# A change to a kernel

A Trainium2 kernel in Tile for eight cores. Each change is traced through the code before it is run; then its result is given, and at the end why.

## The inputs

From the reference program:

~~~python
kernel_name = 'mk_adj_preln_d2_adj_r2_fb5e5c'
~~~

The reference program's inputs, by name, type and shape, before any split over the cores:

~~~text
x: bfloat16 [128, 64, 256]
adj: bfloat16 [64, 64]
L0_gnn_Wq: bfloat16 [256, 256]
L0_gnn_Wk: bfloat16 [256, 256]
L0_gnn_Wv: bfloat16 [256, 256]
L1_gnn_w3_w: bfloat16 [256, 512]
L1_gnn_w3_b: bfloat16 [256]
L1_gnn_u3_w: bfloat16 [256, 256]
L1_gnn_u3_b: bfloat16 [256]
L1_gnn_w4_w: bfloat16 [256, 512]
L1_gnn_w4_b: bfloat16 [256]
L1_gnn_w5_w: bfloat16 [256, 512]
L1_gnn_w5_b: bfloat16 [256]
L1_gnn_u5_w: bfloat16 [256, 256]
L1_gnn_u5_b: bfloat16 [256]
~~~

## The kernel

This version passes the check below.

~~~python
import concourse.bass as bass
from concourse import mybir
from concourse.libnrt import PhysicalAddress, logical_to_physical_core_id
from concourse.masks import make_identity
from concourse.replica_groups import get_dma_mask_from_physical
AF = mybir.ActivationFunctionType
OP = mybir.AluOpType
BF = mybir.dt.bfloat16
F32 = mybir.dt.float32
PE, ACT, DVE, POOL = "PE", "ACT", "DVE", "POOL"
NG = 4
ARMS = 512
def input_shard_spec():
    return {"x": (("core_a", "core_b", "hbm"), None, None)}
class Plan:
    LAT = {PE: 0.24, ACT: 0.22, DVE: 0.16, POOL: 0.15}
    def __init__(self, banks):
        self.ops, self.banks = [], banks
    def op(self, eng, dur, fn, deps=(), acq=None, rel=(), ready=0.0, bonus=0.0, alt=None):
        o = dict(i=len(self.ops), eng=eng, dur=dur, fn=fn, alt=alt, deps=[d for d in deps if d is not None],
                 acq=acq, rel=rel, ready=ready, bonus=bonus, tail=0.0)
        self.ops.append(o)
        return o
    def run(self):
        succ = {o["i"]: [] for o in self.ops}
        for o in self.ops:
            for d in o["deps"]:
                succ[d["i"]].append(o)
        for o in reversed(self.ops):
            o["tail"] = o["dur"] + max([s["tail"] + self.LAT[o["eng"]] for s in succ[o["i"]]], default=0.0)
        free = dict(self.banks)
        engt = {e: 0.0 for e in (PE, ACT, DVE, POOL)}
        todo, done, releases, t = list(self.ops), {}, [], 0.0
        order = []
        while todo:
            progress = False
            for r in [r for r in releases if r[0] <= t]:
                free[r[1]] += 1
                releases.remove(r)
            for e in engt:
                if engt[e] > t + 1e-9:
                    continue
                best = None
                for o in todo:
                    if (o["eng"] != e and not (o["alt"] and o["alt"][0] == e)) or o["ready"] > t:
                        continue
                    if any(d["i"] not in done or done[d["i"]] + (self.LAT[d["eng"]] if d["eng"] != e else (0.0 if e == PE else 0.06)) > t + 1e-9 for d in o["deps"]):
                        continue
                    if o["acq"] and free[o["acq"]] <= 0:
                        continue
                    p = o["tail"] + o["bonus"]
                    if best is None or p > best[0]:
                        best = (p, o)
                if best:
                    o = best[1]
                    todo.remove(o)
                    order.append(o)
                    if o["eng"] != e:
                        o["eng"], o["dur"], o["fn"] = o["alt"]
                    o["start"] = t
                    done[o["i"]] = t + o["dur"]
                    engt[e] = t + o["dur"]
                    if o["acq"]:
                        free[o["acq"]] -= 1
                    for tag in o["rel"]:
                        releases.append((t + o["dur"] + 0.1, tag))
                    progress = True
            if not progress:
                t += 0.01
                assert t < 1000, "plan is stuck"
        self.end = max(done.values())
        return order
def kernel(tc, ins, outs):
    nc = tc.nc
    out = outs[0]
    pools = [
        tc.tile_pool(name="const", bufs=1),
        tc.tile_pool(name="work", bufs=8),
        tc.tile_pool(name="psum", bufs=8, space=bass.MemoryType.PSUM),
    ]
    cst, wk, ps = [p.__enter__() for p in pools]
    groups = [list(range(8))]
    x_rows = ins["x"][:, :, :].flatten_outer_dims().rearrange("(g j p) d -> g p j d", g=NG, p=128)
    xt = [cst.tile([128, 2, 256], BF, name=f"x{g}") for g in range(NG)]
    adjb = cst.tile([128, 128], BF, name="adjb")
    bias_n = cst.tile([128, 5, 2], BF, name="bias_n")
    def wtile(name, cols):
        return cst.tile([128, 2, cols], BF, name="n_" + name)
    def load_w(t, name, eng):
        eng.dma_start(out=t[:], in_=ins[name][:, :].rearrange("(o p) i -> p o i", p=128))
    wq, wkk, wv = wtile("wq", 256), wtile("wk", 256), wtile("wv", 256)
    w4, w3, w5 = wtile("w4", 512), wtile("w3", 512), wtile("w5", 512)
    u3, u5 = wtile("u3", 256), wtile("u5", 256)
    ident = cst.tile([128, 128], BF, name="ident")
    nident = cst.tile([128, 128], BF, name="nident")
    ones = cst.tile([128, 1], BF, name="ones")
    mhalf = cst.tile([128, 2], F32, name="mhalf")
    br = cst.tile([128, 2], F32, name="br")
    bz = cst.tile([128, 2], F32, name="bz")
    bh = cst.tile([128, 2], F32, name="bh")
    x1 = [cst.tile([128, 2, 256], BF, name=f"x1_{g}") for g in range(NG)]
    res = [cst.tile([128, 2, 256], BF, name=f"res{g}") for g in range(NG)]
    recv = cst.tile([128, NG, 7, 2, 256], BF, name="recv")
    nc.vector.memset(adjb[:], 0.0)
    nc.sync.dma_start(out=xt[0][:], in_=x_rows[0])
    load_w(wq, "L0_gnn_Wq", nc.scalar)
    load_w(wkk, "L0_gnn_Wk", nc.scalar)
    nc.sync.dma_start(out=xt[1][:], in_=x_rows[1])
    load_w(wv, "L0_gnn_Wv", nc.sync)
    for b in range(2):
        nc.sync.dma_start(out=adjb[b * 64:(b + 1) * 64, b * 64:(b + 1) * 64], in_=ins["adj"][:, :])
    load_w(w4, "L1_gnn_w4_w", nc.sync)
    load_w(u3, "L1_gnn_u3_w", nc.sync)
    nc.sync.dma_start(out=xt[2][:], in_=x_rows[2])
    load_w(w3, "L1_gnn_w3_w", nc.sync)
    load_w(w5, "L1_gnn_w5_w", nc.sync)
    load_w(u5, "L1_gnn_u5_w", nc.sync)
    nc.sync.dma_start(out=xt[3][:], in_=x_rows[3])
    for k, nm in enumerate(["w4_b", "w3_b", "u3_b", "w5_b", "u5_b"]):
        nc.sync.dma_start(out=bias_n[:, k, :], in_=ins["L1_gnn_" + nm][:].rearrange("(o p) -> p o", p=128))
    make_identity(nc, ident[:])
    nc.vector.memset(ones[:], 1.0)
    nc.vector.memset(mhalf[:], -0.5)
    pl = Plan({"f": 6, "b": 2})
    T = {}
    def acopy(o, i):
        nc.scalar.activation(o, i, AF.Copy)
    def vcopy(o, i):
        nc.vector.tensor_copy(o, i)
    def psum(key, shape, dt=F32, tag="f"):
        T[key] = ps.tile(shape, dt, name="p_" + key.split(".")[0], tag=tag, bufs={"f": 6, "b": 2}[tag])
        return T[key]
    def work(key, shape, dt=BF, bufs=8):
        T[key] = wk.tile(shape, dt, name="w_" + key.split(".")[0], bufs=bufs)
        return T[key]
    def evac(key, pkey, dep, B):
        return pl.op(ACT, 0.478, lambda: acopy(work(key, [128, 2, 256])[:], T[pkey][:]), [dep], rel=["f"],
                     alt=(DVE, 0.6, lambda: vcopy(work(key, [128, 2, 256])[:], T[pkey][:])), **B)
    BIG = 100.0
    def f_nid():
        nc.vector.tensor_scalar(out=nident[:], in0=ident[:], scalar1=-1.0, scalar2=None, op0=OP.mult)
    o_nid = pl.op(DVE, 0.1, f_nid, ready=3.0)
    def f_bias():
        for o_, k1, k2 in ((br, 0, 2), (bz, 1, 2), (bh, 3, 4)):
            nc.gpsimd.tensor_tensor(out=o_[:], in0=bias_n[:, k1, :], in1=bias_n[:, k2, :], op=OP.add)
    o_bias = pl.op(POOL, 0.45, f_bias, ready=11.0, bonus=-20)
    def f_m():
        pm = psum("m", [128, 2, 256])
        for dk in range(2):
            for ek in range(2):
                nc.tensor.matmul(pm[:, dk, :], wq[:, ek, dk * 128:(dk + 1) * 128], wkk[:, ek, :],
                                 start=(ek == 0), stop=(ek == 1))
    mq = cst.tile([128, 2, 256], BF, name="mq")
    o_m = pl.op(ACT, 0.478, lambda: acopy(mq[:], T["m"][:]), [pl.op(PE, 0.85, f_m, ready=3.0, acq="f", bonus=BIG)], rel=["f"], bonus=BIG)
    def prep(name, terms, ready, bonus, deps=()):
        dst = cst.tile([128, 2, 256], BF, name="t_" + name)
        def f():
            p = psum(name, [128, 2, 256])
            for ki in range(2):
                for ot in range(2):
                    for n, (t, off, idn) in enumerate(terms):
                        nc.tensor.matmul(p[:, ki, ot * 128:(ot + 1) * 128],
                                         t[:, ot, off + ki * 128: off + (ki + 1) * 128], idn[:],
                                         start=(n == 0), stop=(n == len(terms) - 1))
        a = pl.op(PE, 0.107 * 4 * len(terms), f, ready=ready, acq="f", bonus=bonus, deps=deps)
        b = pl.op(ACT, 0.478, lambda: acopy(dst[:], T[name][:]), [a], rel=["f"], bonus=bonus)
        return dst, b
    wvt, o_wv = prep("wv", [(wv, 0, ident)], 3.5, BIG)
    adjt = cst.tile([128, 128], BF, name="adjt")
    def f_adj():
        p = psum("adj", [128, 128], BF, "b")
        nc.tensor.transpose(p[:], adjb[:], ident[:])
    o_adj = pl.op(DVE, 0.131, lambda: vcopy(adjt[:], T["adj"][:]), [pl.op(PE, 0.107, f_adj, ready=4.5, acq="b")], rel=["b"])
    w4t, o_w4 = prep("w4", [(w4, 0, ident), (w4, 256, ident)], 5.0, 20)
    u3t, o_u3 = prep("u3", [(u3, 0, ident)], 5.5, 20)
    w34t, o_w34 = prep("w34", [(w3, 0, ident), (w3, 256, ident), (w4, 0, nident), (w4, 256, nident)], 7.0, 10, [o_nid])
    w5t, o_w5 = prep("w5", [(w5, 0, ident), (w5, 256, ident)], 7.7, 10)
    u5t, o_u5 = prep("u5", [(u5, 0, ident)], 8.0, 10)
    def layernorm_relu(g, src, nm, deps, ready=0.0, bonus=0.0):
        k = f"{nm}{g}"
        def f1():
            s6 = work("s6." + k, [128, 2, 6], F32)
            mv = work("mv." + k, [128, 2, 2], F32)
            for j in range(2):
                nc.vector.bn_stats(out=s6[:, j, :], in_=src[:, j, :])
            for j in range(2):
                nc.vector.bn_aggr(out=mv[:, j, :], in_=s6[:, j, :])
        def f2():
            mv = T["mv." + k]
            ve = work("ve." + k, [128, 2], F32)
            rstd = work("rstd." + k, [128, 2], F32)
            nm_ = work("nm." + k, [128, 2], F32)
            nb = work("nb." + k, [128, 2], F32)
            nc.gpsimd.tensor_scalar(out=ve[:], in0=mv[:, :, 1], scalar1=1e-5, scalar2=None, op0=OP.add)
            nc.gpsimd.tensor_scalar(out=nm_[:], in0=mv[:, :, 0], scalar1=-1.0, scalar2=None, op0=OP.mult)
            nc.gpsimd.tensor_tensor(out=rstd[:], in0=ve[:], in1=mhalf[:], op=OP.pow)
            nc.gpsimd.tensor_tensor(out=nb[:], in0=nm_[:], in1=rstd[:], op=OP.mult)
        def f3():
            h = work("hrow." + k, [128, 2, 256], bufs=12)
            for j in range(2):
                nc.scalar.activation(h[:, j, :], src[:, j, :], AF.Relu, bias=T["nb." + k][:, j:j + 1], scale=T["rstd." + k][:, j:j + 1])
        def f4():
            p = psum("tc." + k, [128, 2, 256], BF, "b")
            h = T["hrow." + k]
            for dk in range(2):
                for j in range(2):
                    nc.tensor.transpose(p[:, dk, j * 128:(j + 1) * 128], h[:, j, dk * 128:(dk + 1) * 128], ident[:])
        def f5():
            vcopy(work("hT." + k, [128, 2, 256], bufs=12)[:], T["tc." + k][:])
        o1 = pl.op(DVE, 0.88, f1, deps, ready=ready, bonus=bonus)
        o2 = pl.op(POOL, 1.25, f2, [o1], bonus=bonus)
        o3 = pl.op(ACT, 0.99, f3, [o2], bonus=bonus)
        o4 = pl.op(PE, 0.28, f4, [o3], acq="b", bonus=bonus)
        o5 = pl.op(DVE, 0.331, f5, [o4], rel=["b"], bonus=bonus)
        return "hrow." + k, "hT." + k, o3, o5
    def group(g, bonus):
        B = dict(bonus=bonus)
        _, h0k, _, o_h0T = layernorm_relu(g, xt[g], "a", [], ready=[2.7, 3.5, 6.5, 8.5][g], bonus=bonus)
        def f_t():
            p, hT = psum(f"t.{g}", [128, 2, 256]), T[h0k]
            for ot in range(2):
                for k in range(2):
                    nc.tensor.matmul(p[:, ot, :], mq[:, k, ot * 128:(ot + 1) * 128], hT[:, k, :], start=(k == 0), stop=(k == 1))
        a = pl.op(PE, 0.54, f_t, [o_h0T, o_m], acq="f", **B)
        o_t = evac(f"tT.{g}", f"t.{g}", a, B)
        def f_v():
            p, hT = psum(f"v.{g}", [128, 2, 256]), T[h0k]
            for j in range(2):
                for k in range(2):
                    nc.tensor.matmul(p[:, j, :], hT[:, k, j * 128:(j + 1) * 128], wvt[:, k, :], start=(k == 0), stop=(k == 1))
        a = pl.op(PE, 0.54, f_v, [o_h0T, o_wv], acq="f", **B)
        o_v = evac(f"vv.{g}", f"v.{g}", a, B)
        def f_r():
            p, hT, tT = psum(f"r.{g}", [128, 2, 128]), T[h0k], T[f"tT.{g}"]
            for j in range(2):
                for k in range(2):
                    nc.tensor.matmul(p[:, j, :], hT[:, k, j * 128:(j + 1) * 128], tT[:, k, j * 128:(j + 1) * 128], start=(k == 0), stop=(k == 1))
        a = pl.op(PE, 0.28, f_r, [o_t], acq="f", **B)
        def f_mask():
            nc.vector.tensor_tensor(out=work(f"rel.{g}", [128, 2, 128])[:], in0=T[f"r.{g}"][:],
                                    in1=adjb[:].unsqueeze(1).broadcast_to([128, 2, 128]), op=OP.mult)
        o_rel = pl.op(DVE, 0.335, f_mask, [a], rel=["f"], **B)
        def f_sq():
            nc.vector.tensor_tensor(out=work(f"sq.{g}", [128, 2, 128])[:], in0=T[f"rel.{g}"][:], in1=T[f"rel.{g}"][:], op=OP.mult)
        o_sq = pl.op(DVE, 0.2, f_sq, [o_rel], **B)
        def f_n():
            p = psum(f"n.{g}", [128, 2])
            for j in range(2):
                nc.tensor.matmul(p[:, j:j + 1], T[f"sq.{g}"][:, j, :], ones[:], start=True, stop=True)
        a = pl.op(PE, 0.07, f_n, [o_sq], acq="f", **B)
        a = pl.op(DVE, 0.07, lambda: vcopy(work(f"n2.{g}", [128, 2], F32)[:], T[f"n.{g}"][:]), [a], rel=["f"], **B)
        def f_rn():
            nc.gpsimd.tensor_tensor(out=work(f"rn.{g}", [128, 2], F32)[:], in0=T[f"n2.{g}"][:], in1=mhalf[:], op=OP.pow)
        o_rn = pl.op(POOL, 0.67, f_rn, [a], **B)
        def f_o():
            p = psum(f"o.{g}", [128, 2, 256])
            for j in range(2):
                nc.tensor.matmul(p[:, j, :], T[f"rel.{g}"][:, j, :], T[f"vv.{g}"][:, j, :], start=True, stop=True)
        a = pl.op(PE, 0.27, f_o, [o_rel, o_v], acq="f", **B)
        def f_x1():
            for j in range(2):
                nc.vector.scalar_tensor_tensor(out=x1[g][:, j, :], in0=T[f"o.{g}"][:, j, :], scalar=T[f"rn.{g}"][:, j:j + 1],
                                               in1=xt[g][:, j, :], op0=OP.mult, op1=OP.add)
        o_x1 = pl.op(DVE, 0.8, f_x1, [a, o_rn], rel=["f"], **B)
        hk, hTk, o_h, o_hT = layernorm_relu(g, x1[g], "b", [o_x1], bonus=bonus)
        for t in range(3):
            hk, hTk, o_h, o_hT = step(g, t, hk, hTk, o_h, o_hT, B)
    def lin(p, w, rk, first, last):
        r = T[rk]
        for ot in range(2):
            for k in range(2):
                nc.tensor.matmul(p[:, ot, :], w[:, k, ot * 128:(ot + 1) * 128], r[:, k, :],
                                 start=(first and ot == 0 and k == 0), stop=(last and k == 1), skip_group_check=True)
    def gate(key, pkey, func, b):
        o_ = work(key, [128, 2, 256])
        for ot in range(2):
            nc.scalar.activation(o_[:, ot, :], T[pkey][:, ot, :], func, bias=b[:, ot:ot + 1])
    def step(g, t, hk, hTk, o_h, o_hT, B):
        s = f".{g}{t}"
        def f_a():
            p, h = psum("a" + s, [128, 2, 256]), T[hk]
            for dk in range(2):
                for j in range(2):
                    nc.tensor.matmul(p[:, dk, j * 128:(j + 1) * 128], h[:, j, dk * 128:(dk + 1) * 128], adjt[:], start=True, stop=True)
        a = pl.op(PE, 0.28, f_a, [o_h, o_adj], acq="f", **B)
        o_aT = evac("aT" + s, "a" + s, a, B)
        o_rz0 = pl.op(PE, 0.54, lambda: lin(psum("rz" + s, [128, 2, 256]), u3t, hTk, True, False), [o_hT, o_u3], acq="f", **B)
        o_rz1 = pl.op(PE, 0.54, lambda: lin(T["rz" + s], w4t, "aT" + s, False, True), [o_rz0, o_aT, o_w4], **B)
        o_r = pl.op(ACT, 0.72, lambda: gate("r" + s, "rz" + s, AF.Sigmoid, br), [o_rz1, o_bias], **B)
        o_rz2 = pl.op(PE, 0.54, lambda: lin(T["rz" + s], w34t, "aT" + s, False, True), [o_r, o_w34], **B)
        o_z = pl.op(ACT, 0.72, lambda: gate("z" + s, "rz" + s, AF.Sigmoid, bz), [o_rz2, o_bias], rel=["f"], **B)
        def tt(key, k0, k1, op, bufs=8):
            nc.vector.tensor_tensor(out=work(key, [128, 2, 256], bufs=bufs)[:], in0=T[k0][:], in1=T[k1][:], op=op)
        o_rh = pl.op(DVE, 0.335, lambda: tt("rh" + s, "r" + s, hTk, OP.mult), [o_r, o_hT], **B)
        o_h0 = pl.op(PE, 0.54, lambda: lin(psum("h" + s, [128, 2, 256]), w5t, "aT" + s, True, False), [o_rz1, o_aT, o_w5], acq="f", **B)
        o_h1 = pl.op(PE, 0.54, lambda: lin(T["h" + s], u5t, "rh" + s, False, True), [o_h0, o_rh, o_u5], **B)
        o_hv = pl.op(ACT, 0.72, lambda: gate("hv" + s, "h" + s, AF.Tanh, bh), [o_h1, o_bias], rel=["f"], **B)
        o_d = pl.op(DVE, 0.335, lambda: tt("d" + s, "hv" + s, hTk, OP.subtract), [o_hv], **B)
        o_e = pl.op(DVE, 0.335, lambda: tt("e" + s, "d" + s, "z" + s, OP.mult), [o_d, o_z], **B)
        o_n = pl.op(DVE, 0.335, lambda: tt("hT" + s, "e" + s, hTk, OP.add, bufs=12), [o_e], **B)
        def f_tr():
            p, hn = psum("tr" + s, [128, 2, 256], BF, "b"), T["hT" + s]
            for j in range(2):
                for dk in range(2):
                    nc.tensor.transpose(p[:, j, dk * 128:(dk + 1) * 128], hn[:, dk, j * 128:(j + 1) * 128], ident[:])
        a = pl.op(PE, 0.28, f_tr, [o_n], acq="b", **B)
        if t == 2:
            def f_res():
                nc.vector.tensor_tensor(out=res[g][:], in0=T["tr" + s][:], in1=x1[g][:], op=OP.add)
            pl.op(DVE, 0.335, f_res, [a], rel=["b"], **B)
            return None, None, None, None
        o_hr = pl.op(DVE, 0.331, lambda: vcopy(work("hrow" + s, [128, 2, 256], bufs=12)[:], T["tr" + s][:]), [a], rel=["b"], **B)
        return "hrow" + s, "hT" + s, o_hr, o_n
    for g in range(NG):
        group(g, bonus=(NG - g) * 4.0)
    order = pl.run()
    print("plan", pl.end, {e: sum(o["dur"] for o in order if o["eng"] == e) for e in (PE, ACT, DVE, POOL)})
    with tc.manual_schedule(engines={mybir.EngineType.PE, mybir.EngineType.Activation, mybir.EngineType.DVE, mybir.EngineType.Pool}):
        for o in order:
            o["fn"]()
    out_rows = out[:, :, :].flatten_outer_dims().rearrange("(r g j p) d -> g p r j d", r=8, g=NG, p=128)
    with tc.collective(replica_groups=groups, shared_outs=[recv[:]], sems=2 * NG) as cc:
        with tc.manual_schedule(engines={mybir.EngineType.Pool, mybir.EngineType.SP}):
            for arm in tc.SwitchCoreId([mybir.EngineType.Pool, mybir.EngineType.SP], n=ARMS):
                rank = arm.logical % 8
                node = arm.node_id_4
                phys = [logical_to_physical_core_id(arm.logical - rank + r, node, trn_type="TRN2") for r in range(8)]
                mask = [get_dma_mask_from_physical(phys[r], phys[0]) if r else 0 for r in range(8)]
                if rank:
                    pa = PhysicalAddress.from_phys(phys[0], node_id=node)
                    for g in range(NG):
                        cc.remote_dma(recv[:, g, rank - 1], res[g][:], remote_sem=cc.sems[2 * g + rank // 4],
                                      pid=pa.pnc, routing_id=pa.rid, dma_engine_mask=mask[rank])
                else:
                    cc.wait_entry_barrier(synchronizes=[recv[:]])
                    for g in range(NG):
                        for half in range(2):
                            cc.wait_inc(cc.sems[2 * g + half], sum(bin(mask[r]).count("1") for r in range(max(1, 4 * half), 4 * half + 4)),
                                        acquire=[recv[:, g, max(0, 4 * half - 1):4 * half + 3]])
                    for g in range(NG):
                        nc.sync.dma_start(out=out_rows[g, :, 0], in_=res[g][:])
                        for j in range(2):
                            nc.sync.dma_start(out=out_rows[g, :, 1:4, j], in_=recv[:, g, 0:3, j])
                        for j in range(2):
                            nc.sync.dma_start(out=out_rows[g, :, 4:8, j], in_=recv[:, g, 3:7, j])
    for p in reversed(pools):
        p.__exit__(None, None, None)
~~~

## The check

Each version is built for the chip and then run in the instruction-level simulator with its race detector on. The run must end, and the outputs must be finite and agree with the reference within bounds. A version can fail by a data race, a semaphore race, a deadlock, NaN or inf, wrong values, a read of memory that it has not written, or a refusal by the build. The simulator fills memory that was never written with NaN and refuses most reads of bytes that still belong to an earlier tile. Tile gives a tile its slot at its first write; tiles of one tag take their slots in the order in which the code first writes them, while other ready work may be reordered; a deadlock over slots is found when the kernel is built.

## Change 1, to the kernel above

~~~diff
--- before.py
+++ after.py
@@ -119,6 +119,17 @@
     for k, nm in enumerate(["w4_b", "w3_b", "u3_b", "w5_b", "u5_b"]):
         nc.sync.dma_start(out=bias_n[:, k, :], in_=ins["L1_gnn_" + nm][:].rearrange("(o p) -> p o", p=128))
     make_identity(nc, ident[:])
+    tb = cst.tile([128, 8], F32, name="tb")
+    nc.vector.memset(tb[:], 1.0)
+    td = cst.tile([128, 8, 256], BF, name="td")
+    nc.vector.memset(td[:], 1.0)
+    nc.gpsimd.tensor_tensor(out=tb[:, 0:1], in0=tb[:, 2:3], in1=tb[:, 4:5], op=OP.pow)
+    nc.gpsimd.tensor_tensor(out=tb[:, 0:4], in0=tb[:, 0:4], in1=tb[:, 4:8], op=OP.pow)
+    nc.vector.tensor_scalar(out=td[:, 0, :], in0=td[:, 1, :], scalar1=tb[:, 0:1], scalar2=tb[:, 1:2], op0=OP.subtract, op1=OP.mult)
+    nc.vector.tensor_scalar(out=td[:, 0, :], in0=td[:, 1, :], scalar1=0.0, scalar2=None, op0=OP.max)
+    nc.scalar.activation(td[:, 2, :], td[:, 3, :], AF.Square)
+    nc.scalar.activation(td[:, 4:6, :], td[:, 6:8, :], AF.Relu)
+    nc.gpsimd.tensor_tensor(out=td[:, 5, :], in0=td[:, 6, :], in1=td[:, 7, :], op=OP.add)
     nc.vector.memset(ones[:], 1.0)
     nc.vector.memset(mhalf[:], -0.5)
     pl = Plan({"f": 6, "b": 2})
@@ -281,7 +292,8 @@
             p, h = psum("a" + s, [128, 2, 256]), T[hk]
             for dk in range(2):
                 for j in range(2):
-                    nc.tensor.matmul(p[:, dk, j * 128:(j + 1) * 128], h[:, j, dk * 128:(dk + 1) * 128], adjt[:], start=True, stop=True)
+                    for b in range(2):
+                        nc.tensor.matmul(p[:, dk, j * 128 + b * 64:j * 128 + (b + 1) * 64], h[b * 64:(b + 1) * 64, j, dk * 128:(dk + 1) * 128], adjt[b * 64:(b + 1) * 64, b * 64:(b + 1) * 64], start=True, stop=True)
         a = pl.op(PE, 0.28, f_a, [o_h, o_adj], acq="f", **B)
         o_aT = evac("aT" + s, "a" + s, a, B)
         o_rz0 = pl.op(PE, 0.54, lambda: lin(psum("rz" + s, [128, 2, 256]), u3t, hTk, True, False), [o_hT, o_u3], acq="f", **B)
~~~

### Trace

1. Hunk by hunk.
 - Hunk 1 adds constant tiles `tb` ([128, 8] F32) and `td` ([128, 8, 256] BF), two DVE memsets, two Pool `pow` ops on `tb`, two DVE `tensor_scalar` ops into `td[:, 0, :]`, two ACT activations into `td[:, 2, :]` and `td[:, 4:6, :]`, and one Pool add into `td[:, 5, :]`.
 - Hunk 2, in `f_a`, replaces each matmul that contracts over 128 partitions by two that contract over 64, `b` in 0 and 1. It touches the "f"-tagged PSUM tile `"a" + s`, the `hrow` tile and `adjt`.

2. Space. `tb` takes 32 bytes per partition and `td` takes 8 × 256 × 2 = 4096. The large constants are: x, x1 and res at 4 KiB each, recv at 4 × 7 × 2 × 256 × 2 = 28672 bytes, the weights at 11264, and eight prepared 1 KiB tiles. The work pool's large tags hold hrow and hT at 12 KiB each, rel and sq at 4 KiB each, and nine tags (tT, vv, aT, r, z, rh, hv, d, e) at 8 KiB each. The sum is well under 208 KiB with 4 KiB more. This closes.

3. Are the bytes read by the new constant ops written first? `nc.vector.memset(tb[:], 1.0)` and `nc.vector.memset(td[:], 1.0)` cover both tiles whole. The first Pool op reads columns 2 and 4 and writes column 0. The second reads 0:4 and 4:8 and writes 0:4 in place. Every base and exponent is 1.0, so each result is 1.0 and no NaN appears.

4. Are these ops ordered? They stand outside `tc.manual_schedule`, where Tile tracks every access. The DVE subtract reads `tb[:, 0:1]` and `tb[:, 1:2]` as pointer scalars, written by Pool, so it is held behind Pool. The second DVE op overwrites `td[:, 0, :]`, a write after a write that Tile also tracks. ACT writes `td[:, 4:6, :]`, then Pool writes `td[:, 5, :]` from slices 6 and 7; that overlap crosses engines and gets a semaphore. Nothing later reads either tile.

5. Are the operands legal? All are in SBUF, so Pool's lack of PSUM access is not met. The two scalars of the subtract share F32. All operands start at partition 0, so the quadrant rule on Vector inputs is not involved. The Pool `pow` form is already used by `f_rn`. Square and Relu activations take whole bf16 slices with shapes [128, 256] and [128, 2, 256] on both sides. Hunk 1 yields at most some time.

6. Values of hunk 2. Before, output columns `j * 128` to `(j + 1) * 128` were h[:, j, dk block] transposed times `adjt`. `adjb` is zeroed and filled only in the blocks 0:64 × 0:64 and 64:128 × 64:128, and `adjt` is its transpose, so the off-diagonal blocks are zero. Output column 64b + c needs only rows 64b to 64b + 63. For dk=0, j=0: b=0 writes columns 0:64 and b=1 writes 64:128. For dk=0, j=1: 128:192 and 192:256. Last trip dk=1, j=1, b=1: 192:256 of the second half. All 512 columns are written, once each. Mathematically the result is unchanged.

7. Are shapes and partitions legal? The stationary operand is [64, 128] and the moving one is [64, 64], both starting at partition 0 or both at 64. The output is [128, 64] from partition 0. Starts at 0 and 64 are allowed row positions, so the build has no visible ground to refuse.

8. Accumulate bits. Each of the eight matmuls has `start=True, stop=True`. Each clears the bits over the bank and overwrites only its own columns. None accumulates afterwards, so a cleared bit of a neighbour costs nothing, and data stay in place. That question closes.

9. Do the eight matmuls stay apart in PSUM? The tile is 2 × 256 × 4 = 2048 bytes, exactly one bank on all four quadrants. With b=0 the operands start at SBUF partition 0, so the matmul occupies row tile 0 (rows 0 to 63). With b=1 they start at 64, so it occupies row tile 64 (rows 64 to 127). The issue order is 0, 64, 0, 64 and so on, all into this same bank, each over output partitions 0 to 127.

10. Does order on the TensorE queue keep them apart? The Trainium skill, on TensorE packing, says matmuls in distinct row groups run concurrently, starting about 4 ns apart, although they begin and end in program order. Completion order therefore does not mean that one ends before the next starts. The skill's PSUM page says different row tiles cannot access one PSUM bank at the same time, that nothing in the hardware restricts it, and that software must synchronise; two such writes into one bank × quadrant raise `PSUM_COLLISION` at four or more columns per matmul. Here each has 64 columns.

11. Does anything printed insert a wait between the b=0 and b=1 matmuls? Inside `f_a` they are adjacent calls of one lambda. Tile gives two TensorE instructions into one bank queue order only, and row tiles are the named exception to that being enough. `manual_schedule` fixes engine order and adds no wait of this kind. The plan's `deps`, `acq` and `rel` work on whole ops, not inside one. So dk=0, j=0 already has two unordered writes from rows 0:64 and 64:128 to one bank, and every later step repeats it.

12. Other matmuls nearby. `lin`, `f_t`, `f_v`, `f_o` and the transposes contract over all 128 partitions, so they occupy every row group and do not overlap one another in this way. The next op after `f_a` uses the full array. The evacuation waits on the matmuls through `T[pkey]`, tracked by Tile. The fault stays within `f_a`.

13. Weighing. Hunk 1 is initialised, ordered and legal. Hunk 2 keeps the values and the shapes but puts two row tiles into one bank back to back without a wait, at the first `f_a` and in all twelve. The forecast is a PSUM bank conflict reported as a data race. The remaining doubt is whether the detector models concurrency between row tiles.

Verdict before the run: it fails with a data race (chance of passing: 17 in 100).

### Result

The version failed with a data race.

~~~text
concourse.bass_interp.WorkerRaceCondition: Worker process crashed during simulation: 1 (exit code 1), 2 (exit code 1), 3 (exit code 1), 4 (exit code 1), 5 (exit code 1), 6 (exit code 1), 7 (exit code 1), 8 (exit code 1)
Worker 1 raised bass_rust.PsumBankConflict: PSUM bank conflict (core 0): PE WRITE(p_a_491) and the earlier PE WRITE(p_a_491) both use PSUM bank 3, partitions 0-31, and nothing orders them: the earlier instruction is PE instruction #260 and engine PE is only synchronized with PE instructions through #234. PSUM collision: two Tensor Engine matmuls from different row tiles (stationary operands at SBUF partitions 0 and 64, tiling mode 64x128) write the same PSUM bank quadrant (partitions 0-127 and 0-127) without ordering. The PE array runs different row tiles of one tiling mode concurrently; on tr [cut]
Prior Instruction I-492 :  PE Matmult wait:S[DVE_88]>=47 out=[dt.float32@p_a_491_set:[[512, 128], [1, 64]]] in=[dt.bfloat16@adjt_172_set:[[128, 64], [1, 64]], dt.bfloat16@w_hrow_470_set:[[512, 64], [1, 128]]] start_tensor_calc=True stop_tensor_calc=True tile_size=(64, 128) tile_position=(0, 0) ldweights=False  layer=timed_kernel
Current Instruction I-493 :  PE Matmult out=[dt.float32@p_a_491_set+64:[[512, 128], [1, 64]]] in=[dt.bfloat16@adjt_172_set+8256:[[128, 64], [1, 64]], dt.bfloat16@w_hrow_470_set+32768:[[512, 64], [1, 128]]] start_tensor_calc=True stop_tensor_calc=True tile_size=(64, 128) tile_position=(64, 0) ldweights=False  layer=timed_kernel
Prior Instruction Traceback:
File "kernel.py", line 332, in kernel
o["fn"]()
File "kernel.py", line 296, in f_a
nc.tensor.matmul(p[:, dk, j * 128 + b * 64:j * 128 + (b + 1) * 64], h[b * 64:(b + 1) * 64, j, dk * 128:(dk + 1) * 128], adjt[b * 64:(b + 1) * 64, b * 64:(b + 1) * 64], start=True, stop=True)
~~~

## Trying a fix

Steps 9 to 11 already found this fault: I-492 at tile_position (0, 0) and I-493 at (64, 0) are the first b=0 and b=1 matmuls of `f_a`, both writing `p_a_491` in bank 3, with PE synchronized only through #234, before #260. A repair must give each row tile its own bank, also counted in the plan.

~~~diff
--- before.py
+++ after.py
@@ -289,12 +289,18 @@
     def step(g, t, hk, hTk, o_h, o_hT, B):
         s = f".{g}{t}"
-        def f_a():
-            p, h = psum("a" + s, [128, 2, 256]), T[hk]
+        def f_a(b):
+            p, h = psum(f"a{b}" + s, [128, 2, 2, 64]), T[hk]
             for dk in range(2):
                 for j in range(2):
-                    for b in range(2):
-                        nc.tensor.matmul(p[:, dk, j * 128 + b * 64:j * 128 + (b + 1) * 64], h[b * 64:(b + 1) * 64, j, dk * 128:(dk + 1) * 128], adjt[b * 64:(b + 1) * 64, b * 64:(b + 1) * 64], start=True, stop=True)
-        a = pl.op(PE, 0.28, f_a, [o_h, o_adj], acq="f", **B)
-        o_aT = evac("aT" + s, "a" + s, a, B)
+                    nc.tensor.matmul(p[:, dk, j, :], h[b * 64:(b + 1) * 64, j, dk * 128:(dk + 1) * 128], adjt[b * 64:(b + 1) * 64, b * 64:(b + 1) * 64], start=True, stop=True)
+        def f_aT(b, copy):
+            if b == 0:
+                work("aT" + s, [128, 2, 256])
+            copy(T["aT" + s][:].rearrange("p k (j c) -> p k j c", c=128)[:, :, :, b * 64:(b + 1) * 64], T[f"a{b}" + s][:])
+        o_aT = None
+        for b in range(2):
+            a = pl.op(PE, 0.14, lambda b=b: f_a(b), [o_h, o_adj], acq="f", **B)
+            o_aT = pl.op(ACT, 0.35, lambda b=b: f_aT(b, acopy), [a, o_aT], rel=["f"],
+                         alt=(DVE, 0.33, lambda b=b: f_aT(b, vcopy)), **B)
         o_rz0 = pl.op(PE, 0.54, lambda: lin(psum("rz" + s, [128, 2, 256]), u3t, hTk, True, False), [o_hT, o_u3], acq="f", **B)
         o_rz1 = pl.op(PE, 0.54, lambda: lin(T["rz" + s], w4t, "aT" + s, False, True), [o_rz0, o_aT, o_w4], **B)
~~~

Each 64-row tile now writes its own live "f" bank, and a bank returns to another row tile only after its copy out. Both copies together fill all 512 columns of `aT`, and the second depends on the first. The pool stays at six plus two banks. The new risks are the changed plan order, which could upset slot reuse, and the four-dimensional view of `aT`; both look small, as each half acquires and releases its own bank. Chance of passing: 86 in 100.

The patched version passed the check.

The run bears out the cause: with `a0` and `a1` in separate banks, the conflict is gone and the values agree, though the patched version was not run on a chip. The patch cures the fault and keeps the 64-row contraction. Separate banks are one repair, not the only one, as the text before the patch has it: a wait that orders the two row tiles' writes to one bank would also meet the rule. It gives up the single evacuation of `aT`: there are two copies per step, the second planned after the first, and up to two banks in use for one step's `a` result. The `tb` and `td` hunk was not tested alone.

## Why change 1 failed

The rule comes from the Trainium skill's PSUM page: different row tiles may not write one bank at the same time, and software must order them; disjoint columns do not help. Before the change, each matmul in `f_a` contracted over all 128 partitions, so consecutive writes came from one full-height tile.

A chip would likely report the collision too (not run): the PSUM page measured error 1004 for such writes at four or more columns; these have 64.

The trace in hindsight. The forecast was right. Steps 9 to 11 decided it. Step 2 is false in one count: "eight prepared 1 KiB tiles"; the code makes seven, `mq` and six `prep` results (wv, w4, u3, w34, w5, u5). The slip does not affect its conclusion. Step 11 calls `f_a` a lambda, but it is a `def`; its two calls are adjacent all the same. Step 12 says that the next op after `f_a` uses the full array, but the plan picks the next PE op by priority and the printed code does not rule out the `f_a` of another group. That one writes its own PSUM tile, so the fault stays within one `f_a`. The doubt in step 13, whether the detector models concurrency between row tiles, is settled: it does. The `tb` and `td` code stays in the patched version, so it is no fault under this check.

To carry over. When a matmul's contraction is split across SBUF partition starts such as 0 and 64, check that matmuls from different row tiles of one tiling mode write different PSUM banks or 32-partition quadrants, or are ordered by a wait or an explicit drain, because disjoint columns and queue order do not separate them.
